# A change to a kernel

A Trainium2 kernel in Tile for eight cores. Each change is traced through the code before it is run; then its result is given, and at the end why.

## The reference

~~~python
import numpy as np
import jax
import jax.numpy as jnp
def _softmax(x, axis=-1):
    return jax.nn.softmax(x, axis=axis)
def _gelu(x):
    return jax.nn.gelu(x, approximate=True)
def _silu(x):
    return jax.nn.silu(x)
def _sigmoid(x):
    return jax.nn.sigmoid(x)
def _layernorm(x, axis=-1, eps=1e-5):
    m = jnp.mean(x, axis=axis, keepdims=True)
    v = jnp.var(x, axis=axis, keepdims=True)
    return (x - m) / jnp.sqrt(v + eps)
def _scatter_add(tgt, idx, src, axis=0):
    return tgt.at[idx].add(src)
def _segment_sum(src, seg, n):
    return jax.ops.segment_sum(src, seg, n)
kernel_name = 'mk_conv_seq_d1_conv_nhwc512_d904c1'
def setup_float32(seed: int = 0):
    np.random.seed(seed)
    _w = jnp.asarray
    def _rec_inputs():
        import jax
        import jax.numpy as jnp
        _gk = jax.random.key(0)
        x = 7.22e-05 + 1 * jax.random.normal(jax.random.fold_in(_gk, 1), (16, 32, 32, 512), jnp.float32)
        return x
    x = _rec_inputs()
    def _L0_conv_setup():
        import jax, jax.numpy as jnp
        import numpy as np
        N_HEADS = 8
        GROUPS = 32
        EPS = 1e-06
        def _group_norm(x, scale, bias):
            B, T, C = x.shape
            xg = x.reshape(B, T, GROUPS, C // GROUPS)
            mean = xg.mean(axis=(1, 3), keepdims=True)
            var = xg.var(axis=(1, 3), keepdims=True)
            xg = (xg - mean) * jax.lax.rsqrt(var + EPS)
            return xg.reshape(B, T, C) * scale + bias
        def _qkv_attention(qkv):
            bs, length, width = qkv.shape
            ch = width // (3 * N_HEADS)
            q, k, v = jnp.split(qkv, 3, axis=-1)
            scale = 1.0 / np.sqrt(np.sqrt(ch))
            q = (q * scale).reshape(bs * N_HEADS, length, ch)
            k = (k * scale).reshape(bs * N_HEADS, length, ch)
            v = v.reshape(bs * N_HEADS, length, ch)
            weight = jnp.einsum('btc,bsc->bts', q, k)
            weight = jax.nn.softmax(weight.astype(jnp.float32), axis=-1).astype(qkv.dtype)
            a = jnp.einsum('bts,bsc->btc', weight, v)
            return a.reshape(bs, length, -1)
        key = jax.random.key(0)
        ks = jax.random.split(key, 4)
        B, H, W, C = (16, 32, 32, 512)
        x = jax.random.normal(ks[0], (B, H, W, C), dtype=jnp.float32)
        norm_scale = jnp.ones((C,), dtype=jnp.float32)
        norm_bias = jnp.zeros((C,), dtype=jnp.float32)
        qkv_w = jax.random.normal(ks[1], (C, 3 * C), dtype=jnp.float32) / np.sqrt(C)
        qkv_b = jax.random.normal(ks[2], (3 * C,), dtype=jnp.float32) * 0.02
        proj_w = jax.random.normal(ks[3], (C, C), dtype=jnp.float32) / np.sqrt(C)
        proj_b = jnp.zeros((C,), dtype=jnp.float32)
        return {'x': x, 'norm_scale': norm_scale, 'norm_bias': norm_bias, 'qkv_w': qkv_w, 'qkv_b': qkv_b, 'proj_w': proj_w, 'proj_b': proj_b}
    _L0_conv_all = _L0_conv_setup()
    _L0_conv_in = {k: v for k, v in _L0_conv_all.items() if k in ('norm_scale', 'norm_bias', 'qkv_w', 'qkv_b', 'proj_w', 'proj_b', )}
    del _L0_conv_all
    return {
        "x": x,
        "L0_conv_norm_scale": _L0_conv_in["norm_scale"],
        "L0_conv_norm_bias": _L0_conv_in["norm_bias"],
        "L0_conv_qkv_w": _L0_conv_in["qkv_w"],
        "L0_conv_qkv_b": _L0_conv_in["qkv_b"],
        "L0_conv_proj_w": _L0_conv_in["proj_w"],
        "L0_conv_proj_b": _L0_conv_in["proj_b"],
    }
def reference_float32(x, L0_conv_norm_scale, L0_conv_norm_bias, L0_conv_qkv_w, L0_conv_qkv_b, L0_conv_proj_w, L0_conv_proj_b):
    import jax
    import jax.numpy as jnp
    def _L0_conv_ref(x, norm_scale, norm_bias, qkv_w, qkv_b, proj_w, proj_b):
        import jax, jax.numpy as jnp
        import numpy as np
        N_HEADS = 8
        GROUPS = 32
        EPS = 1e-06
        def _group_norm(x, scale, bias):
            B, T, C = x.shape
            xg = x.reshape(B, T, GROUPS, C // GROUPS)
            mean = xg.mean(axis=(1, 3), keepdims=True)
            var = xg.var(axis=(1, 3), keepdims=True)
            xg = (xg - mean) * jax.lax.rsqrt(var + EPS)
            return xg.reshape(B, T, C) * scale + bias
        def _qkv_attention(qkv):
            bs, length, width = qkv.shape
            ch = width // (3 * N_HEADS)
            q, k, v = jnp.split(qkv, 3, axis=-1)
            scale = 1.0 / np.sqrt(np.sqrt(ch))
            q = (q * scale).reshape(bs * N_HEADS, length, ch)
            k = (k * scale).reshape(bs * N_HEADS, length, ch)
            v = v.reshape(bs * N_HEADS, length, ch)
            weight = jnp.einsum('btc,bsc->bts', q, k)
            weight = jax.nn.softmax(weight.astype(jnp.float32), axis=-1).astype(qkv.dtype)
            a = jnp.einsum('bts,bsc->btc', weight, v)
            return a.reshape(bs, length, -1)
        b = x.shape[0]
        spatial = x.shape[1:-1]
        c = x.shape[-1]
        xf = x.reshape(b, -1, c)
        h = _group_norm(xf, norm_scale, norm_bias)
        qkv = h @ qkv_w + qkv_b
        h = _qkv_attention(qkv)
        h = h @ proj_w + proj_b
        return (xf + h).reshape(b, *spatial, c)
    def _gn(v, G=32, eps=1e-5):
        B_, H_, W_, C_ = v.shape
        g = v.reshape(B_, H_, W_, G, C_ // G)
        m = jnp.mean(g, axis=(1, 2, 4), keepdims=True)
        s = jnp.var(g, axis=(1, 2, 4), keepdims=True)
        return ((g - m) / jnp.sqrt(s + eps)).reshape(v.shape)
    def _ln_c(v, eps=1e-6):
        m = jnp.mean(v, axis=-1, keepdims=True)
        s = jnp.var(v, axis=-1, keepdims=True)
        return (v - m) / jnp.sqrt(s + eps)
    def _ln_t(v, eps=1e-5):
        m = jnp.mean(v, axis=-1, keepdims=True)
        s = jnp.var(v, axis=-1, keepdims=True)
        return (v - m) / jnp.sqrt(s + eps)
    def _to_tokens(v):
        B_, H_, W_, C_ = v.shape
        return v.reshape(B_, H_ * W_, C_)
    def _from_tokens(t, like):
        return t.reshape(like.shape)
    x = _L0_conv_ref(x, L0_conv_norm_scale, L0_conv_norm_bias, L0_conv_qkv_w, L0_conv_qkv_b, L0_conv_proj_w, L0_conv_proj_b)
    return x
_drawn_inputs = setup_float32
def setup_float32(seed=0):
    import zlib
    import numpy as np
    out = dict(_drawn_inputs(seed))
    spreads = {'L0_conv_norm_scale': (1.0, 0.6),
     'L0_conv_norm_bias': (0.0, 0.1),
     'L0_conv_proj_b': (0.0, 0.1)}
    factors = {'L0_conv_qkv_b': 8.0}
    for name, (base, spread) in spreads.items():
        noise = np.random.default_rng([zlib.crc32(name.encode()), seed]).standard_normal(out[name].shape)
        drawn = base * np.exp(spread * noise) if base else spread * noise
        out[name] = jnp.asarray(drawn.astype(out[name].dtype))
    for name, factor in factors.items():
        out[name] = (out[name] * factor).astype(out[name].dtype)
    return out
def setup_inputs():
    return {k: jnp.asarray(v).astype(jnp.bfloat16) for k, v in setup_float32(0).items()}
def reference(**inputs):
    out = reference_float32(**{k: v.astype(jnp.float32) for k, v in inputs.items()})
    return jax.tree.map(lambda v: v.astype(jnp.bfloat16), out)
~~~

## The kernel

This version passes the check below.

~~~python
import contextlib
import concourse.bass as bass
from concourse import mybir
from concourse.kernels.custom_comms.operand import get_peer_info
from concourse.libnrt import PhysicalAddress, ArmIdentity
BF = mybir.dt.bfloat16
F32 = mybir.dt.float32
ALU = mybir.AluOpType
ACTF = mybir.ActivationFunctionType
ENG = mybir.EngineType
Z_MIN, Z_MAX = 1e-20, 1e20
NH = 16
GP = 3
NS = NH - 3
VW = 66
def input_shard_spec():
    return {"x": (("core_a", "core_b", "hbm"), None, None, None)}
def kernel(tc, ins, outs):
    nc = tc.nc
    x = ins["x"].rearrange("b h w c -> (b h w) c")
    out = outs[0].rearrange("b h w c -> (b h w) c")
    gam, bet = ins["L0_conv_norm_scale"], ins["L0_conv_norm_bias"]
    qkv_w, qkv_b = ins["L0_conv_qkv_w"], ins["L0_conv_qkv_b"]
    proj_w, proj_b = ins["L0_conv_proj_w"], ins["L0_conv_proj_b"]
    halves = [(h, th) for h in range(NS, NH) for th in range(2)]
    stage = nc.dram_tensor("stage", [8, NS, 128, 512], BF)
    stage_s = {u: nc.dram_tensor(f"stage_{u[0]}_{u[1]}", [8, 64, 512], BF) for u in halves}
    with tc.sbuf_pool(name="const", bufs=1) as cp, \
         contextlib.ExitStack() as ps_stack:
        wp = ps_stack.enter_context(tc.sbuf_pool(name="work", bufs=3))
        psS = ps_stack.enter_context(tc.psum_pool(name="psS", bufs=3))
        psF = ps_stack.enter_context(tc.psum_pool(name="psF", bufs=2))
        x_sb = [cp.tile([128, 4, 512], BF, name=f"x{i}") for i in range(4)]
        xb_all = cp.tile([128, NH, 512], BF, name="xb_all")
        xb = [xb_all[:, h] for h in range(NH)]
        wq = cp.tile([128, 4, 1536], BF, name="wq")
        wpj = cp.tile([128, 4, 512], BF, name="wpj")
        prow = cp.tile([16, 128], BF, name="prow")
        prm = cp.tile([128, 16], F32, name="prm")
        mhalf = cp.tile([128, 4], F32, name="mhalf")
        ident = cp.tile([128, 128], BF, name="ident")
        ones = cp.tile([128, 2], BF, name="ones")
        junk = cp.tile([128, 2], F32, name="junk")
        warm = cp.tile([128, 512], BF, name="warm")
        gavg = [cp.tile([128, 128], F32, name=f"gavg{b}") for b in range(2)]
        vb = cp.tile([128, 512], BF, name="vb")
        pb = cp.tile([128, 512], BF, name="pb")
        xT = [cp.tile([128, 4, 1024], BF, name=f"xT{b}") for b in range(2)]
        q_all = cp.tile([128, NH, 8, 128], BF, name="q_all")
        qd = [q_all[:, h] for h in range(NH)]
        k_all = cp.tile([128, NH, 4, 128], BF, name="k_all")
        kT = [k_all[:, h] for h in range(NH)]
        v_all = cp.tile([128, NH, 8, VW], BF, name="v_all")
        v = [v_all[:, h] for h in range(NH)]
        o = [cp.tile([128, 512], BF, name=f"o{h}") for h in range(NS)]
        o_a = cp.tile([128, len(halves) - 1, 256], BF, name="oa")
        o_b = cp.tile([128, 1, 256], BF, name="ob")
        o_s = {u: o_a[:, i, :] for i, u in enumerate(halves[:-1])} | {halves[-1]: o_b[:, 0, :]}
        xs = cp.tile([128, len(halves), 256], BF, name="xs")
        pbs = cp.tile([128, 256], BF, name="pbs")
        rz = cp.tile([128, 2 * NH, 4], F32, name="rz")
        mv = [cp.tile([128, 4, 2], F32, name=f"mv{b}") for b in range(2)]
        ab = [cp.tile([128, 2, 4], F32, name=f"ab{b}") for b in range(2)]
        zok = cp.tile([128, 8 * NH], F32, name="zok")
        zcnt = cp.tile([128, 2], F32, name="zcnt")
        onesf = cp.tile([128, 128], F32, name="onesf")
        mine = cp.tile([16, 16], F32, name="mine")
        every = cp.tile([16, 8, 16], F32, name="every")
        flag = cp.tile([1, 1], F32, name="flag")
        flag_i = cp.tile([1, 1], mybir.dt.int32, name="flag_i")
        st1 = cp.tile([128, 4, 4, 6], F32, name="st1")
        xr = x.rearrange("(g t p) c -> g p t c", t=2, p=128)
        def load_x(eng, i):
            eng.dma_start(out=x_sb[i // 2][:, 2 * (i % 2):2 * (i % 2) + 2, :], in_=xr[i])
        def load_xT(b, t0, t1):
            nc.sync.dma_start_transpose(out=xT[b][:, :, t0:t1], in_=x[b * 1024 + t0:b * 1024 + t1, :])
        wr = qkv_w.rearrange("(k p) n -> p k n", p=128)
        load_x(nc.sync, 0)
        load_x(nc.scalar, 1)
        nc.scalar.dma_start(out=prow[0:4, :], in_=gam.rearrange("(k p) -> k p", p=128))
        nc.scalar.dma_start(out=prow[4:8, :], in_=bet.rearrange("(k p) -> k p", p=128))
        nc.scalar.dma_start(out=prow[8:16, :], in_=qkv_b[0:1024].rearrange("(k p) -> k p", p=128))
        load_x(nc.sync, 2)
        load_x(nc.sync, 3)
        load_xT(0, 0, 128)
        nc.sync.dma_start(out=wq[:, :, 0:512], in_=wr[:, :, 0:512])
        nc.sync.dma_start(out=wq[:, :, 512:1024], in_=wr[:, :, 512:1024])
        load_xT(0, 128, 512)
        load_xT(0, 512, 1024)
        nc.sync.dma_start(out=wq[:, :, 1024:1536], in_=wr[:, :, 1024:1536])
        nc.sync.dma_start(out=vb[:], in_=qkv_b[1024:1536].partition_broadcast(128))
        nc.sync.dma_start(out=pb[:], in_=proj_b[:].partition_broadcast(128))
        load_xT(1, 0, 512)
        load_xT(1, 512, 1024)
        nc.sync.dma_start(out=wpj[:], in_=proj_w.rearrange("(k p) n -> p k n", p=128))
        for i in range(4, 8):
            load_x(nc.sync, i)
        xsr = x[NS * 128:, :].rearrange("(u t) (c n) -> c t u n", t=64, c=2)
        for c in range(2):
            nc.sync.dma_start(out=xs[64 * c:64 * c + 64], in_=xsr[c])
            nc.sync.dma_start(out=pbs[64 * c:64 * c + 64, :], in_=proj_b[256 * c:256 * c + 256].partition_broadcast(64))
        CY = 1.0 / 1.95
        class Clock:
            pe, act, dve = 0.0, 0.0, 0.0
            f_free = [0.0, 0.0]
            f_next = 0
            s_free = [0.0, 0.0, 0.0]
            s_next = 0
            rows = 128
        ck = Clock()
        PJS = 530
        def pe_run(cost, rows, after):
            ck.pe = max(ck.pe, after)
            if rows != ck.rows:
                ck.pe += 109
                ck.rows = rows
            ck.pe += cost
        def f_at():
            return ck.f_free[ck.f_next]
        def f_begin(after=0.0):
            ck.pe = max(ck.pe, after, f_at())
        def pe_step(cost):
            pe_run(cost, 128, 0.0)
        def f_end(dve_cost):
            ck.dve = max(ck.dve, ck.pe + 200) + dve_cost
            ck.f_free[ck.f_next] = ck.dve + 150
            ck.f_next ^= 1
            return ck.dve + 150
        def f_tile(shape, dt):
            return psF.tile(shape, dt, name="F", tag="F")
        def stat_part(i):
            for k in range(2 * (i % 2), 2 * (i % 2) + 2):
                nc.vector.bn_stats(st1[:, k, i // 2, :], xT[1][:, k, (i // 2) * 256:(i // 2) * 256 + 256])
            ck.dve = max(ck.dve, ck.pe) + 660
            yield 20
        def var_of(mean, e2, var):
            nc.scalar.activation(var, mean, ACTF.Square)
            nc.vector.scalar_tensor_tensor(var, e2, 1e-6, var, ALU.add, ALU.subtract)
            nc.vector.tensor_scalar(var, var, 1e-6, None, ALU.max)
        def scale_offset(b, mg, rs):
            nc.vector.tensor_tensor(ab[b][:, 0, :], rs, prm[:, 0:4], ALU.mult)
            nc.vector.tensor_tensor(mg, mg, rs, ALU.mult)
            nc.vector.tensor_tensor(ab[b][:, 1, :], prm[:, 4:8], mg, ALU.subtract)
        def stat_end():
            for k in range(4):
                nc.vector.bn_aggr(mv[1][:, k, :], st1[:, k, :, :])
            m2 = wp.tile([128, 4], F32, name="m2")
            nc.vector.tensor_tensor(m2[:], mv[1][:, :, 0], mv[1][:, :, 0], ALU.mult)
            nc.vector.tensor_tensor(mv[1][:, :, 1], mv[1][:, :, 1], m2[:], ALU.add)
            ck.dve = max(ck.dve, ck.pe) + 1200
            stat_done.append(ck.dve + 200)
            yield 20
        stat_done = []
        def chain1():
            f_begin(stat_done[0])
            gp = f_tile([128, 4, 2], F32)
            nc.tensor.matmul(gp[:], gavg[1][:], mv[1][:], start=True, stop=True)
            gs = cp.tile([128, 4, 2], F32, name="gs1")
            mg = cp.tile([128, 4], F32, name="mg1")
            var = cp.tile([128, 4], F32, name="var1")
            nc.vector.tensor_copy(gs[:], gp[:])
            nc.vector.tensor_tensor(var[:], gs[:, :, 0], gs[:, :, 0], ALU.mult)
            nc.vector.scalar_tensor_tensor(var[:], gs[:, :, 1], 1e-6, var[:], ALU.add, ALU.subtract)
            nc.vector.tensor_scalar(var[:], var[:], 1e-6, None, ALU.max)
            nc.gpsimd.tensor_tensor(var[:], var[:], mhalf[:], ALU.pow)
            nc.vector.tensor_tensor(mg[:], gs[:, :, 0], prm[:, 0:4], ALU.mult)
            late.extend([mg, var])
            pe_step(300)
            f_end(700)
            ck.dve += 1000
            yield 300
        late = []
        def chain1_end():
            scale_offset(1, late[0][:], late[1][:])
            ck.dve += 500
            yield 20
        def normalise(b, k, t0, t1):
            nc.vector.tensor_scalar(xT[b][:, k, t0:t1], xT[b][:, k, t0:t1], ab[b][:, 0, k:k + 1],
                                    ab[b][:, 1, k:k + 1], ALU.mult, ALU.add)
            ck.dve = max(ck.dve, ck.pe) + 160 + (t1 - t0) * 0.3
        def normalise1(k):
            normalise(1, k, 0, 1024)
            yield 20
        def qk_tile(which, h):
            b, t0 = h // 8, (h % 8) * 128
            f_begin()
            ps = f_tile([128, 4, 128], F32)
            order = [(j, k) for j in range(4) for k in range(4)]
            if h == 0:
                order.sort(key=lambda jk: jk[1])
            for i, (j, k) in enumerate(order):
                col = which * 512 + j * 128
                nc.tensor.matmul(ps[:, j, :], wq[:, k, col:col + 128], xT[b][:, k, t0:t0 + 128],
                                 start=(i == 0), stop=(i == 15), skip_group_check=True)
                if i % 4 == 3:
                    pe_step(512 * CY)
                    if i < 15:
                        yield 263
            bias = prm[:, 8 + which * 4:12 + which * 4].unsqueeze(2)
            if which == 1:
                f_end(605)
                for j0, j1 in ((0, 1), (1, 4)) if h == 0 else ((0, 4),):
                    nc.vector.tensor_tensor(kT[h][:, j0:j1, :], ps[:, j0:j1, :],
                                            bias[:, j0:j1].to_broadcast([128, j1 - j0, 128]), ALU.add)
            else:
                q5 = qd[h][:].rearrange("p (j r) t -> p j r t", r=2)
                nc.vector.tensor_tensor(q5[:, :, 0, :], ps[:], bias.to_broadcast([128, 4, 128]), ALU.add)
                f_end(605)
                for d, s in ((64, 0), (0, 64)):
                    nc.vector.tensor_copy(q5[d:d + 64, :, 1, :], q5[s:s + 64, :, 0, :])
                    ck.dve += 210
            if h in qk_half or h == 0:
                qk_done[h] = ck.dve + 150
            qk_half.add(h)
            yield 263
        def v_tile(h):
            b, t0 = h // 8, (h % 8) * 128
            f_begin()
            ps = f_tile([128, 512], F32)
            for k in range(4):
                nc.tensor.matmul(ps[:], xT[b][:, k, t0:t0 + 128], wq[:, k, 1024:1536], start=(k == 0), stop=(k == 3))
                pe_step(512 * CY)
                if k < 3:
                    yield 263
            nc.vector.tensor_tensor(v[h][:, :, 0:64], ps[:].rearrange("p (a c) -> p a c", c=64),
                                    vb[:].rearrange("p (a c) -> p a c", c=64), ALU.add)
            v_done[h] = f_end(605)
            yield 263
        pt, exp_done, qk_done, v_done = {}, {}, {}, {}
        qk_half = set()
        def s_pair(p):
            hh, j = p // 4, p % 4
            h, th = hh // 2, hh % 2
            ps = psS.tile([128, 2, 512], F32, name="S", tag="S")
            for r in range(2):
                qr = qd[h][64 * r:64 * r + 64, 4 * th:4 * th + 4, :]
                if h >= NS:
                    qr = qd[h][64 * r:64 * r + 64].rearrange("p (j b) t -> p b j t", b=2)[:, :, :, 64 * th:64 * th + 64]
                nc.tensor.matmul(ps[:, r, :], kT[h][64 * r:64 * r + 64, j, :], qr, start=True, stop=True)
            if j == 0:
                pt[hh] = wp.tile([128, 4, 2, 512], BF, name="pt", bufs=4)
            nc.scalar.activation(pt[hh][:, j, :, :], ps[:], ACTF.Exp, scale=0.125)
            pe_run(512 * CY, 64, ck.s_free[ck.s_next])
            ck.act = max(ck.act, ck.pe + 200) + 905
            exp_done[p] = ck.s_free[ck.s_next] = ck.act + 150
            ck.s_next = (ck.s_next + 1) % 3
        a_t, aT_t, a_s = {}, {}, {}
        tr_ready, pj_ready = {}, {}
        def av_at(hh, j=3):
            return max(exp_done[4 * hh + j], f_at(), v_done[hh // 2])
        def av_mm(ps, hh, j):
            h = hh // 2
            for r in range(2):
                for tt in range(4):
                    c = (((tt ^ r) & 1) * 2 + tt // 2 if h >= NS else tt ^ r) * 128
                    nc.tensor.matmul(ps[:, tt, 0:65], pt[hh][:, j, r, c:c + 128], v[h][:, 2 * j + r, 0:65],
                                     start=(j == 0 and r == 0 and tt == 0), stop=(j == 3 and r == 1 and tt == 3),
                                     skip_group_check=True)
        def av_norm(ps, hh):
            h, th = hh // 2, hh % 2
            if h >= NS:
                a = a_s[h, th] = wp.tile([128, 4, 64], BF, name="as", bufs=5)
            else:
                if th == 0:
                    a_t[h] = wp.tile([128, 8, 64], BF, name="a", bufs=6)
                a = a_t[h][:, 4 * th:4 * th + 4, :]
            nc.vector.reciprocal(rz[:, hh, :].unsqueeze(2), ps[:, :, 64:65])
            nc.vector.tensor_tensor(a[:], ps[:, :, 0:64], rz[:, hh, :].unsqueeze(2).to_broadcast([128, 4, 64]), ALU.mult)
        def av_half(hh):
            f_begin(av_at(hh))
            ps = f_tile([128, 4, 128], F32)
            for j in range(4):
                av_mm(ps, hh, j)
                pe_step(8 * 33.4)
                if j < 3:
                    yield 0
            av_norm(ps, hh)
            done = f_end(555)
            if hh >= 2 * NS:
                tr_ready[hh // 2, hh % 2] = done
            elif hh % 2:
                tr_ready[hh // 2] = done
            yield 0
        def trs_mm(u, ps, copy):
            av = a_s.pop(u)[:].rearrange("p a c -> p (a c)")
            for m in range(2):
                nc.tensor.transpose(ps[:, m, :], av[:, m * 128:(m + 1) * 128], ident[:])
            aT_t[u] = wp.tile([128, 4, 64], BF, name="aTs", bufs=3)
            copy(aT_t[u][:], ps[:].rearrange("p m (j t) -> p (m j) t", j=2))
        def pjs_mm(u, ps):
            at = aT_t.pop(u)
            for k in range(4):
                for c in range(2):
                    nc.tensor.matmul(ps[64 * c:64 * c + 64, :], at[:, k, :], wpj[:, k, 256 * c:256 * c + 256],
                                     start=(k == 0), stop=(k == 3), skip_group_check=True)
            nc.vector.tensor_tensor(o_s[u], ps[:], xs[:, halves.index(u), :], ALU.add)
        def trs_tile(u):
            f_begin(tr_ready[u])
            trs_mm(u, f_tile([128, 2, 128], BF), nc.vector.tensor_copy)
            pe_step(131)
            pj_ready[u] = f_end(210)
            yield 131
        def pjs_tile(u):
            f_begin(pj_ready[u])
            pjs_mm(u, f_tile([128, 256], F32))
            pe_step(PJS)
            f_end(340)
            yield PJS
        def last_check(i, hs):
            rzf = rz[:, hs, :].rearrange("p a b -> p (a b)")
            ok = zok[:, hs.start * 4:hs.stop * 4]
            nc.vector.tensor_scalar(ok, rzf, Z_MIN, None, ALU.is_ge)
            nc.vector.scalar_tensor_tensor(ok, rzf, Z_MAX, ok, ALU.is_le, ALU.mult, accum_out=zcnt[:, i:i + 1])
        def finish_last():
            L = 2 * NH - 1
            av = psS.tile([128, 4, 128], F32, name="avl", tag="S")
            for j in range(4):
                av_mm(av, L, j)
            av_norm(av, L)
            last_check(0, slice(0, L))
            last_check(1, slice(L, L + 1))
            for th in range(2):
                trs_mm((NH - 1, th), psS.tile([128, 2, 128], BF, name="trl", tag="S"), nc.scalar.copy)
            for th in range(2):
                pjs_mm((NH - 1, th), f_tile([128, 256], F32))
            cnt = psS.tile([128, 16], F32, name="cnt", tag="S")
            for i in range(2):
                nc.tensor.matmul(cnt[:], onesf[:], zcnt[:, i:i + 1].to_broadcast([128, 16]), start=(i == 0), stop=(i == 1))
            nc.scalar.copy(mine[:], cnt[0:16, :])
        def tr_tile(hs):
            f_begin(tr_ready[hs[-1]])
            ps = f_tile([128, len(hs), 4, 128], BF)
            for i, h in enumerate(hs):
                av = a_t.pop(h)[:].rearrange("p a c -> p (a c)")
                for k in range(4):
                    nc.tensor.transpose(ps[:, i, k, :], av[:, k * 128:(k + 1) * 128], ident[:])
                pe_step(512 * CY)
            aT = wp.tile([128, 2, 4, 128], BF, name="aT", bufs=3)
            nc.vector.tensor_copy(aT[:, 0:len(hs)], ps[:])
            done = f_end(70 + 270 * len(hs))
            for i, h in enumerate(hs):
                aT_t[h] = aT[:, i]
                pj_ready[h] = done
            yield 263 * len(hs)
        def pj_tile(h):
            f_begin(pj_ready[h])
            ps = f_tile([128, 512], F32)
            at = aT_t.pop(h)
            for k in range(4):
                nc.tensor.matmul(ps[:], at[:, k, :], wpj[:, k, :], start=(k == 0), stop=(k == 3))
                pe_step(512 * CY)
                if k < 3:
                    yield 263
            nc.vector.tensor_tensor(o[h][:], ps[:], xb[h][:], ALU.add)
            f_end(605)
            yield 263
        def xb_tile(h):
            nc.gpsimd.tensor_tensor(xb[h][:], x_sb[h // 4][:, h % 4, :], pb[:], ALU.add)
        with tc.manual_schedule(engines={ENG.PE, ENG.Activation, ENG.DVE, ENG.Pool}):
            nc.vector.memset(warm[:], 0.0)
            nc.vector.memset(ones[:], 1.0)
            nc.scalar.activation(junk[:, 0:1], ones[:, 0:1], ACTF.Sqrt)
            nc.gpsimd.memset(ident[:], 1.0)
            nc.gpsimd.affine_select(out=ident[:], in_=ident[:], compare_op=ALU.is_equal, fill=0.0, base=0,
                                    pattern=[[-1, 128]], channel_multiplier=1)
            for b, n in ((0, 16 * 1024.0), (1, 16.0)):
                nc.gpsimd.memset(gavg[b][:], 1.0 / n)
                g3 = gavg[b][:].rearrange("p (a c) -> p a c", c=16)
                nc.gpsimd.affine_select(out=g3, in_=g3, compare_op=ALU.is_ge, fill=0.0, base=0,
                                        pattern=[[-16, 8], [0, 16]], channel_multiplier=1)
                nc.gpsimd.affine_select(out=g3, in_=g3, compare_op=ALU.is_ge, fill=0.0, base=15,
                                        pattern=[[16, 8], [0, 16]], channel_multiplier=-1)
            nc.gpsimd.memset(mhalf[:], -0.5)
            for h in range(8):
                nc.gpsimd.memset(v[h][:, :, 64:66], 1.0)
            wps = psF.tile([128, 512], F32, name="wps", tag="F")
            for i in range(5):
                nc.tensor.matmul(wps[:], warm[:, 0:128], warm[:], start=True, stop=True)
            prow_ps = f_tile([128, 16], BF)
            gram = psS.tile([128, 2, 512], F32, name="gram", tag="S")
            def gram_part(tb):
                for k in range(4):
                    xk = x_sb[tb // 4][:, tb % 4, k * 128:(k + 1) * 128]
                    nc.tensor.matmul(gram[:, 0, k * 128:(k + 1) * 128], xk, xk, start=(tb == 0 and k == 0),
                                     stop=(tb == 7 and k == 3), skip_group_check=True)
                    nc.tensor.matmul(gram[:, 1, k:k + 1], xk, ones[:, 0:1], start=(tb == 0 and k == 0),
                                     stop=(tb == 7 and k == 3), skip_group_check=True)
            for tb in range(8):
                gram_part(tb)
            nc.tensor.transpose(prow_ps[:], prow[:], ident[0:16, 0:16])
            wps = psS.tile([128, 512], F32, name="wps1", tag="S")
            for i in range(4):
                nc.tensor.matmul(wps[:], warm[:, 0:128], warm[:], start=True, stop=True)
            dscr = wp.tile([128, 4, 128], BF, name="dscr")
            for k in range(4):
                nc.vector.scalar_tensor_tensor(dscr[:, k, :], gram[:, 0, k * 128:(k + 1) * 128], 1.0, ident[:],
                                               ALU.mult, ALU.mult, accum_out=mv[0][:, k, 1:2])
            nc.vector.tensor_copy(mv[0][:, :, 0], gram[:, 1, 0:4])
            nc.vector.tensor_copy(prm[:], prow_ps[:])
            gp = psS.tile([128, 4, 2], F32, name="gp", tag="S")
            nc.tensor.matmul(gp[:], gavg[0][:], mv[0][:], start=True, stop=True)
            wps = psS.tile([128, 512], F32, name="wps2", tag="S")
            for i in range(5):
                nc.tensor.matmul(wps[:], warm[:, 0:128], warm[:], start=True, stop=True)
            mg = cp.tile([128, 4], F32, name="mg0")
            var = cp.tile([128, 4], F32, name="var0")
            var_of(gp[:, :, 0], gp[:, :, 1], var[:])
            nc.vector.tensor_tensor(mg[:], gp[:, :, 0], prm[:, 0:4], ALU.mult)
            nc.scalar.activation(var[:], var[:], ACTF.Sqrt)
            nc.vector.reciprocal(var[:], var[:])
            scale_offset(0, mg[:], var[:])
            for k in range(4):
                normalise(0, k, 0, 128)
            nc.scalar.activation(junk[:, 1:2], ones[:, 0:1], ACTF.Exp)
            def qk_part(ps, which, j0, j1):
                order = [(j, k) for k in range(4) for j in range(j0, j1)]
                if which:
                    order.sort()
                for i, (j, k) in enumerate(order):
                    col = which * 512 + j * 128
                    nc.tensor.matmul(ps[:, j - j0, :], wq[:, k, col:col + 128], xT[0][:, k, 0:128], start=(i == 0),
                                     stop=(i == len(order) - 1), skip_group_check=True)
            def q_evac(ps, j0, j1):
                q5 = qd[0][:].rearrange("p (j r) t -> p j r t", r=2)[:, j0:j1]
                nc.vector.tensor_tensor(q5[:, :, 0, :], ps[:], prm[:, 8 + j0:8 + j1].unsqueeze(2).to_broadcast([128, j1 - j0, 128]),
                                        ALU.add)
                for d, s in ((64, 0), (0, 64)):
                    nc.vector.tensor_copy(q5[d:d + 64, :, 1, :], q5[s:s + 64, :, 0, :])
            q01 = f_tile([128, 2, 128], F32)
            qk_part(q01, 0, 0, 2)
            k0 = psS.tile([128, 1, 128], F32, name="k0", tag="S")
            qk_part(k0, 1, 0, 1)
            k123 = f_tile([128, 3, 128], F32)
            qk_part(k123, 1, 1, 4)
            q_evac(q01, 0, 2)
            nc.scalar.activation(kT[0][:, 0, :], k0[:, 0, :], ACTF.Identity, bias=prm[:, 12:13])
            nc.vector.tensor_tensor(kT[0][:, 1:4, :], k123[:], prm[:, 13:16].unsqueeze(2).to_broadcast([128, 3, 128]), ALU.add)
            qk_half.add(0)
            qk_done[0] = 0.0
            s_pair(0)
            q23 = f_tile([128, 2, 128], F32)
            qk_part(q23, 0, 2, 4)
            s_pair(1)
            s_pair(2)
            q_evac(q23, 2, 4)
            for k in range(4):
                normalise(0, k, 128, 1024)
            for f in range(0, 3):
                xb_tile(f)
            ck.pe = 1700.0
            ck.rows = 64
            ck.dve = 4500.0
            ck.f_free = [1000.0, 2000.0]
            fill = []
            for i in range(8):
                fill.append((14 + 2 * i, 20, stat_part, (i,)))
            fill.append((35, 20, stat_end, ()))
            fill.append((38, 300, chain1, ()))
            fill.append((40, 20, chain1_end, ()))
            for k in range(4):
                fill.append((41 + k, 20, normalise1, (k,)))
            for h in range(NH):
                if h:
                    fill.append((h * 8 - 3, 1050, qk_tile, (0, h)))
                    fill.append((h * 8 - 1, 1050, qk_tile, (1, h)))
                fill.append((h * 8 + 4, 1050, v_tile, (h,)))
                if h < NH - 4:
                    if h % 2:
                        fill.append((min(101, h * 8 + 19), 526, tr_tile, ((h - 1, h),)))
                    fill.append((min(103 + h % 2 * 3, h * 8 + 22), 1050, pj_tile, (h,)))
                elif h < NS:
                    fill.append((h * 8 + 13 - h % 2, 263, tr_tile, ((h,),)))
                    fill.append((h * 8 + 15 - h % 2, 1050, pj_tile, (h,)))
                elif h < NH - 1:
                    for th in range(2):
                        fill.append((h * 8 + 3 + 2 * th, 131, trs_tile, ((h, th),)))
                        fill.append((h * 8 + 4 + 2 * th, PJS, pjs_tile, ((h, th),)))
            fill.sort(key=lambda f: f[0])
            fill_xb = list(range(3, NH))
            chain_fns = (stat_part, stat_end, chain1, chain1_end, normalise1)
            def ready(f):
                chain = [g for g in fill if g[2] in chain_fns]
                if chain and (f[2] in chain_fns and f is not chain[0] or f[2] in (qk_tile, v_tile) and f[3][-1] >= 8):
                    return 1e18
                if f[2] is chain1:
                    return stat_done[0] if stat_done else 1e18
                if f[2] is tr_tile:
                    return tr_ready.get(f[3][0][-1], 1e18)
                if f[2] is trs_tile:
                    return tr_ready.get(f[3][0], 1e18)
                if f[2] in (pj_tile, pjs_tile):
                    return pj_ready.get(f[3][0], 1e18)
                return 0.0
            credit, avq, hh_next, p0, job = 1500.0, [], 0, GP, None
            while p0 < 128 or job or avq and avq[0] < 2 * NH - 1 or fill:
                force = [f for f in fill if f[2] is qk_tile and f[3][1] * 8 <= p0 + GP - 1]
                s_at = None
                if p0 < 128 and not force and len(avq) <= 2 and (p0 + GP - 1) // 8 in qk_done or p0 >= 126 and p0 < 128:
                    s_at = max(ck.s_free[(ck.s_next + i) % 3] - 263 * i for i in range(GP))
                    s_at = max(s_at, qk_done[min(127, p0 + GP - 1) // 8])
                hungry = p0 >= 96 and ck.act < ck.pe + 500
                if s_at is not None and s_at <= ck.pe + 20 and (credit <= 0 or hungry):
                    what = 'S'
                elif job:
                    what = 'J'
                else:
                    av = None
                    if avq and avq[0] < 2 * NH - 1:
                        need = [f for f in fill if f[2] is v_tile and f[3][0] == avq[0] // 2]
                        if need:
                            force = force or need
                        else:
                            av = av_at(avq[0])
                    chain = [f for f in fill if f[2] in chain_fns]
                    if force and chain and force[0][3][-1] >= 8:
                        force = chain
                    cand = None
                    urgent = [f for f in fill if f[2] in (trs_tile, pjs_tile) and ready(f) <= ck.pe + 100]
                    for f in urgent + (force[:1] or fill):
                        if f[2] in (stat_part, stat_end, chain1_end, normalise1):
                            at = max(ck.pe, ck.dve - 1000, ready(f))
                        else:
                            at = max(f_at(), ready(f))
                        if at < 1e17 and (cand is None or at < cand[0] - 1):
                            cand = (at, f)
                            if at <= ck.pe:
                                break
                    opts = []
                    if av is not None:
                        opts.append((max(av, ck.pe + 20), 0, 'A'))
                    if cand:
                        opts.append((max(cand[0], ck.pe + 20), -1 if cand[1][2] is pjs_tile or cand[1][2] is trs_tile and p0 >= 126 or cand[1][3] == ((NS, 1),) and cand[1][2] is pjs_tile else 1 if credit > 0 or force else 3, 'F'))
                    if s_at is not None:
                        opts.append((max(s_at, ck.pe + 20), 2, 'S'))
                    what = min(opts)[2]
                    if what == 'A':
                        job = av_half(avq.pop(0))
                    elif what == 'F':
                        fill.remove(cand[1])
                        job = cand[1][2](*cand[1][3])
                if what != 'S':
                    cost = next(job, None)
                    if cost is None:
                        job = None
                    else:
                        credit -= cost
                    continue
                for p in range(p0, min(128, p0 + GP)):
                    s_pair(p)
                if fill_xb:
                    xb_tile(fill_xb.pop(0))
                    if not fill_xb:
                        nc.gpsimd.tensor_tensor(xs[:], xs[:], pbs[:].unsqueeze(1).to_broadcast([128, len(halves), 256]), ALU.add)
                if p0 == 3:
                    for h in range(8, NH):
                        nc.gpsimd.memset(v[h][:, :, 64:66], 1.0)
                    nc.gpsimd.memset(onesf[:], 1.0)
                p0 += GP
                credit, cum = 0.0, 0.0
                for f in fill:
                    cum += f[1]
                    credit = max(credit, cum / max(1, (f[0] - p0) // GP + 1))
                credit = max(credit, cum / max(1, (128 - p0) / GP + 1))
                while 4 * hh_next + 3 < min(p0, 128):
                    avq.append(hh_next)
                    hh_next += 1
            finish_last()
            ps_stack.close()
        group = [list(range(8))]
        outr = out.rearrange("(r h p) c -> r h p c", r=8, p=128)
        shared = [stage[:], *[stage_s[u][:] for u in halves], every[:]]
        with tc.collective(replica_groups=group, shared_outs=shared, sems=NS + len(halves) + 1) as cc:
            def send_half(u):
                i = halves.index(u)
                sem = cc.sems[NS + i]
                h, th = u
                if rank == 0:
                    cc.wait_inc(sem, 2 * inc, acquire=[stage_s[u][:]])
                    nc.sync.dma_start(out=outr[1:8, h, 64 * th:64 * th + 64, :], in_=stage_s[u][1:8])
                else:
                    for c in range(2):
                        cc.remote_dma(stage_s[u][rank][:, 256 * c:256 * c + 256], o_s[u][64 * c:64 * c + 64, :], remote_sem=sem,
                                      pid=peer.peer_pid, routing_id=peer.peer_routing_id, dma_engine_mask=peer.peer_dma_mask)
            def store_halves(tile, i0, n):
                o_r = outr[0].rearrange("h (b t) (c n) -> c t (h b) n", b=2, c=2)[:, :, 2 * NS + i0:2 * NS + i0 + n, :]
                for c in range(2):
                    nc.sync.dma_start(out=o_r[c], in_=tile[64 * c:64 * c + 64])
            n = len(halves)
            stores = {halves[2]: (o_a[:, 0:2], 0, 2), halves[-2]: (o_a[:, 2:], 2, n - 3), halves[-1]: (o_b, n - 1, 1)}
            for arm in tc.SwitchCoreId(engines=[ENG.Pool, ENG.SP]):
                rank, base, inc, peer = _route(arm)
                if rank == 0:
                    cc.wait_entry_barrier(synchronizes=shared)
                for h in range(NS):
                    if rank == 0:
                        nc.sync.dma_start(out=out[h * 128:(h + 1) * 128, :], in_=o[h][:])
                        cc.wait_inc(cc.sems[h], inc, acquire=[stage[:, h]])
                        nc.sync.dma_start(out=outr[1:8, h], in_=stage[1:8, h])
                    else:
                        cc.remote_dma(stage[rank, h], o[h][:], remote_sem=cc.sems[h], pid=peer.peer_pid,
                                      routing_id=peer.peer_routing_id, dma_engine_mask=peer.peer_dma_mask)
                for u in halves:
                    if rank == 0 and u in stores:
                        store_halves(*stores[u])
                    send_half(u)
            flag_sem = cc.sems[NS + len(halves)]
            cc.remote_dma_broadcast_einops(every[:], mine[:], remote_sem=flag_sem, repeat="R p f -> S p R f")
            cc.wait_inc(flag_sem, 16, acquire=[every[:]])
        nc.vector.tensor_reduce(flag[:], every[0:1, :, :], mybir.AxisListType.XY, ALU.min)
        nc.vector.tensor_scalar(flag_i[:], flag[:], 128.0 * 8 * NH - 0.5, None, ALU.is_ge)
        good = nc.values_load(flag_i[0:1, 0:1], min_val=0, max_val=1)
        with tc.If(good == 0, preferred_fallthrough_block=False):
            stage_f = nc.dram_tensor("stage_f", [8, NH, 128, 512], BF)
            with tc.sbuf_pool(name="safe", bufs=2) as sp, \
                 tc.psum_pool(name="safe_s", bufs=1) as fps, \
                 tc.psum_pool(name="safe_t", bufs=1) as fpt:
                o_f = sp.tile([128, NH, 512], BF, name="of", bufs=1)
                with tc.For_i(0, NH, 1) as h:
                    one = bass.ds(h, 1)
                    kh = sp.tile([128, 1, 512], BF, name="fk")
                    vh = sp.tile([128, 1, 8, VW], BF, name="fv")
                    qh = sp.tile([128, 1, 1024], BF, name="fq")
                    nc.scalar.copy(kh[:], k_all[:, one].rearrange("p h j s -> p h (j s)"))
                    nc.scalar.copy(vh[:], v_all[:, one])
                    nc.scalar.copy(qh[:], q_all[:, one].rearrange("p h b t -> p h (b t)"))
                    a = sp.tile([128, 8, 64], BF, name="fa")
                    with tc.For_i(0, 4, 1) as t2:
                        q2 = sp.tile([128, 1, 2, 128], BF, name="fq2")
                        nc.scalar.copy(q2[:], qh[:, 0, :].rearrange("p (u b t) -> p u b t", u=4, b=2)[:, bass.ds(t2, 1)])
                        for t in range(2):
                            sc = fps.tile([128, 2, 512], F32, name="fsc")
                            for r in range(2):
                                half = slice(64 * r, 64 * r + 64)
                                nc.tensor.matmul(sc[:, r, :], q2[half, 0, t ^ r, :], kh[half, 0, :], start=True, stop=True)
                            mx = sp.tile([128, 1], F32, name="fmx")
                            nc.vector.tensor_reduce(mx[:], sc[:], mybir.AxisListType.XY, ALU.max)
                            nc.vector.tensor_scalar(mx[:], mx[:], -0.125, None, ALU.mult)
                            pr = sp.tile([128, 2, 4, 128], BF, name="fpr")
                            z = sp.tile([128, 1], F32, name="fz")
                            nc.scalar.activation(pr[:].rearrange("p r j s -> p r (j s)"), sc[:], ACTF.Exp, bias=mx[:],
                                                 scale=0.125, accum_out=z[:])
                            pps = fpt.tile([128, 8, 128], BF, name="fpps")
                            for i in range(8):
                                nc.tensor.transpose(pps[:, i, :], pr[:, i // 4, i % 4, :], ident[:])
                            pT = sp.tile([128, 8, 128], BF, name="fpT")
                            nc.vector.tensor_copy(pT[:], pps[:])
                            aps = fpt.tile([128, 64], F32, name="faps")
                            for i in range(8):
                                nc.tensor.matmul(aps[:], pT[:, i, :], vh[:, 0, 2 * (i % 4) + i // 4, 0:64], start=(i == 0),
                                                 stop=(i == 7))
                            nc.vector.reciprocal(z[:], z[:])
                            nc.vector.tensor_scalar(a[:].rearrange("p (u b) c -> p u b c", b=2)[:, bass.ds(t2, 1), t, :],
                                                    aps[:].unsqueeze(1), z[:, 0:1], None, ALU.mult)
                    tps = fpt.tile([128, 4, 128], BF, name="ftps")
                    for k in range(4):
                        nc.tensor.transpose(tps[:, k, :], a[:, 2 * k:2 * k + 2, :].rearrange("p a c -> p (a c)"), ident[:])
                    aT = sp.tile([128, 4, 128], BF, name="faT")
                    nc.vector.tensor_copy(aT[:], tps[:])
                    ops = fpt.tile([128, 512], F32, name="fops")
                    for k in range(4):
                        nc.tensor.matmul(ops[:], aT[:, k, :], wpj[:, k, :], start=(k == 0), stop=(k == 3))
                    nc.vector.tensor_tensor(o_f[:, one, :], ops[:].unsqueeze(1), xb_all[:, one, :], ALU.add)
                with tc.collective(replica_groups=group, shared_outs=[stage_f[:]], sems=1, stream="safe") as cc:
                    for arm in tc.SwitchCoreId(engines=[ENG.Pool, ENG.SP]):
                        rank, base, inc, peer = _route(arm)
                        if rank == 0:
                            cc.wait_entry_barrier(synchronizes=[stage_f[:]])
                            nc.sync.dma_start(out=outr[0].rearrange("h p c -> p h c"), in_=o_f[:])
                            cc.wait_inc(cc.sems[0], inc, acquire=[stage_f[:]])
                            nc.sync.dma_start(out=outr[1:8], in_=stage_f[1:8])
                        else:
                            cc.remote_dma(stage_f[rank].rearrange("h p c -> p h c"), o_f[:], remote_sem=cc.sems[0], pid=peer.peer_pid,
                                          routing_id=peer.peer_routing_id, dma_engine_mask=peer.peer_dma_mask)
def _route(arm):
    rank = arm.logical % 8
    base = arm.logical - rank
    inc = sum(bin(get_peer_info(_pa(base + r), arm.pa).peer_dma_mask).count("1") for r in range(1, 8)) if rank == 0 else 0
    return rank, base, inc, get_peer_info(arm.pa, _pa(base)) if rank else None
def _pa(logical):
    for k in range(128):
        a = ArmIdentity(k, n=128)
        if a.logical == logical:
            return a.pa
    raise KeyError(logical)
~~~

## The check

Each version is built for the chip and then run in the instruction-level simulator with its race detector on. The run must end, and the outputs must be finite and agree with the reference within bounds. A version can fail by a data race, a semaphore race, a deadlock, NaN or inf, wrong values, a read of memory that it has not written, or a refusal by the build. The simulator fills memory that was never written with NaN and refuses most reads of bytes that still belong to an earlier tile. Tile gives a tile its slot at its first write; tiles of one tag take their slots in the order in which the code first writes them, while other ready work may be reordered; a deadlock over slots is found when the kernel is built.

## Change 1, to the kernel above

~~~diff
--- before.py
+++ after.py
@@ -86,8 +86,8 @@
         nc.sync.dma_start(out=wq[:, :, 0:512], in_=wr[:, :, 0:512])
         nc.sync.dma_start(out=wq[:, :, 512:1024], in_=wr[:, :, 512:1024])
         load_xT(0, 128, 512)
+        nc.sync.dma_start(out=wq[:, :, 1024:1536], in_=wr[:, :, 1024:1536])
         load_xT(0, 512, 1024)
-        nc.sync.dma_start(out=wq[:, :, 1024:1536], in_=wr[:, :, 1024:1536])
         nc.sync.dma_start(out=vb[:], in_=qkv_b[1024:1536].partition_broadcast(128))
         nc.sync.dma_start(out=pb[:], in_=proj_b[:].partition_broadcast(128))
         load_xT(1, 0, 512)
@@ -170,6 +170,7 @@
             ck.dve += 1000
             yield 300
         late = []
+        norm_rest = [0, 1, 2, 3]
         def chain1_end():
             scale_offset(1, late[0][:], late[1][:])
             ck.dve += 500
@@ -183,6 +184,8 @@
             yield 20
         def qk_tile(which, h):
             b, t0 = h // 8, (h % 8) * 128
+            while h >= 3 and norm_rest:
+                normalise(0, norm_rest.pop(0), 384, 1024)
             f_begin()
             ps = f_tile([128, 4, 128], F32)
             order = [(j, k) for j in range(4) for k in range(4)]
@@ -215,6 +218,8 @@
             yield 263
         def v_tile(h):
             b, t0 = h // 8, (h % 8) * 128
+            while h >= 3 and norm_rest:
+                normalise(0, norm_rest.pop(0), 384, 1024)
             f_begin()
             ps = f_tile([128, 512], F32)
             for k in range(4):
@@ -444,12 +449,12 @@
             s_pair(2)
             q_evac(q23, 2, 4)
             for k in range(4):
-                normalise(0, k, 128, 1024)
+                normalise(0, k, 128, 384)
             for f in range(0, 3):
                 xb_tile(f)
             ck.pe = 1700.0
             ck.rows = 64
-            ck.dve = 4500.0
+            ck.dve = 3500.0
             ck.f_free = [1000.0, 2000.0]
             fill = []
             for i in range(8):
@@ -547,6 +552,8 @@
                     continue
                 for p in range(p0, min(128, p0 + GP)):
                     s_pair(p)
+                if norm_rest and p0 > 3:
+                    normalise(0, norm_rest.pop(0), 384, 1024)
                 if fill_xb:
                     xb_tile(fill_xb.pop(0))
                     if not fill_xb:
~~~

### Trace

1. Hunks in order.
 - The sync queue issues the `wq[:, :, 1024:1536]` load before `load_xT(0, 512, 1024)` instead of after it.
 - New Python list `norm_rest = [0, 1, 2, 3]`.
 - `qk_tile` and `v_tile` drain that list when h >= 3, each pop issuing `normalise(0, k, 384, 1024)` on the Vector engine.
 - The prologue normalises columns 128:384 instead of 128:1024.
 - `ck.dve` starts at 3500.
 - The S branch pops one entry when p0 > 3.
 No pool, tag, shape or semaphore changes; `xT[0]`, `ab[0]` and the Vector stream are touched.

2. Load swap. Does anything need the old order? Destinations are `wq` columns 1024:1536 and `xT[0]` columns 512:1024, which are disjoint, and both sources are inputs. The Trainium skill warns that transposing DMAs on two streams corrupt each other; every `load_xT` uses `nc.sync`, so there is one stream, and a plain load between transposes needs nothing. First readers, `v_tile(0)` and the deferred normalise, wait for the landed data by their tile dependencies. Closed.

3. Coverage of `xT[0]`. Per k: prologue 0:128, then 128:384, then 384:1024 from the list. The union is 0:1024 with no overlap, so no column is scaled twice. `pop(0)` yields 0, 1, 2, 3 once each, whichever of the three sites takes it.

4. Are raw columns ever read?
 - h=0: reads 0:128, ready.
 - h=1: 128:256; h=2: 256:384, both in the prologue range.
 - h=3: 384:512, the first deferred column. Both generators run `while h >= 3 and norm_rest:` before `f_begin()` and the first matmul, so all four calls precede in program order.
 - h=7: 896:1024, covered by the list being empty or by the same loop.
 - h>=8: reads `xT[1]`; a drain there would be harmless.
 `v_tile(3)` before `qk_tile(0, 3)` is also covered. `gram_part` reads `x_sb`, and `stat_part` reads `xT[1]`. Closed by the loop line in both functions.

5. S-branch trips. At p0=3, `p0 > 3` is false. At p0=6, 9, 12, 15 one pop each gives k=0..3, unless a drain came earlier. At p0=18 the list is empty. A pop may fall inside a suspended `qk_tile(0, 2)`, whose matmuls read 256:384; the write is to 384:1024, so it is disjoint. If the dependency were tracked coarsely, the chain would run forward only: earlier matmul, normalise, later matmul.

6. Operands. `normalise` reads `ab[0][:, 0, k:k + 1]` and `ab[0][:, 1, k:k + 1]`. Is `ab[0]` overwritten before the late call? `scale_offset(0, ...)` writes it in the prologue; `chain1_end` calls `scale_offset(1, ...)`, writing `ab[1]`. Both pointer scalars are F32 and all operands start at partition 0. Input and output are the same bf16 pattern, 630 columns over [128], so the in-place form has exactly equal ranges. Legal.

7. Could the Vector queue block? The deferred call waits for the two transposes that cover 384:512 and 512:1024, and for `ab[0]`. DMA loads depend on no compute here. In the drain path it stands before a new F tile, and a job finishes before the next begins, so evacuation of earlier F tiles is already issued. No cycle.

8. The planner. Changed `ck.dve` values alter the emitted order. Does it still respect dependencies? `av_at` is reached only when no `v_tile` remains in `fill`; qk, transpose and projection choices use `ready`. `chain1_end` reads `late[0]`, and it is in `chain_fns`. While a stat entry remains, that entry is earlier in `fill`, so `chain1_end` is not `chain[0]` and `ready` returns 1e18 for it. After `stat_end`, `chain1` waits for `stat_done`, up to about 1400 later than `ck.pe`, while `chain1_end` still gets 1e18 from `ready`, as `chain1` is before it in `fill`. So `chain1_end` cannot be chosen before `chain1`, whatever other entry, A or S choice is there.

9. Does the change reach the stat entries? Four calls add about 349 each to `ck.dve`, near 1400 in total, against 1000 removed from the start plus shorter prologue work. The pops are at p0 6 to 15, while the stat entries have deadlines 14 to 35, so their displacement should have faded by then. The full clock cannot be run by hand; a shifted order stays an open possibility, not a finding. The same holds for `pt` and `a` slot pressure, where the `len(avq) <= 2` gate is unchanged.

10. Weighing. No value, race or ordering fault was found. The riskiest new access is the first read of `xT[0]` 384:512 in head 3, closed by `while h >= 3 and norm_rest:` ahead of the matmuls. What remains is a planner order that shifts so that a slot cycle forms, which would surface at build. The forecast is a pass.

Verdict before the run: it passes the check (chance of passing: 86 in 100).

### Result

The version passed the check.

## Why change 1 passed

A near version gave wrong values:

~~~text
AssertionError: relative error 5.672685e-02 > 2e-2
assert 0.05672684967624849 < 0.02
~~~

From that version to this one:

~~~diff
--- before.py
+++ after.py
@@ -171,4 +171,5 @@
             yield 300
         late = []
+        norm_rest = [0, 1, 2, 3]
         def chain1_end():
             scale_offset(1, late[0][:], late[1][:])
@@ -184,4 +185,6 @@
         def qk_tile(which, h):
             b, t0 = h // 8, (h % 8) * 128
+            while h >= 3 and norm_rest:
+                normalise(0, norm_rest.pop(0), 384, 1024)
             f_begin()
             ps = f_tile([128, 4, 128], F32)
@@ -216,4 +219,6 @@
         def v_tile(h):
             b, t0 = h // 8, (h % 8) * 128
+            while h >= 3 and norm_rest:
+                normalise(0, norm_rest.pop(0), 384, 1024)
             f_begin()
             ps = f_tile([128, 512], F32)
@@ -548,6 +553,6 @@
                 for p in range(p0, min(128, p0 + GP)):
                     s_pair(p)
-                if 6 <= p0 < 18:
-                    normalise(0, (p0 - 6) // GP, 384, 1024)
+                if norm_rest and p0 > 3:
+                    normalise(0, norm_rest.pop(0), 384, 1024)
                 if fill_xb:
                     xb_tile(fill_xb.pop(0))
~~~

The weak place is head 3. The prologue now normalises `xT[0]` only to column 384, while `qk_tile` and `v_tile` of head 3 read 384:512. Tile orders a read and a write as the code emits them, so a matmul emitted ahead of the write legally reads raw x. The planner fixes that order, and an entry's deadline is no lower bound: `qk_tile` (0, 3) has deadline 21 but may be picked sooner, as `ready` returns 0.0 for it.

What keeps it right is `while h >= 3 and norm_rest:` at the head of both generators. It runs on the job's first `next`, directly after selection and before any matmul. The shared list with `pop(0)` makes each k happen once, so the S branch cannot repeat a drained slice.

The near version had only `if 6 <= p0 < 18:`, with k = `(p0 - 6) // GP`; k=3 came at p0=15, whatever tiles had already been emitted. Its run ended finite, with relative error 5.672685e-02 against 2e-2. Both versions make the four calls once each, so the lines that differ change only when the calls are emitted: some head 3 (or later) matmuls were emitted before their slice was normalised. The message does not show which tile and which k. The deciding rule, that dependencies follow emission order, comes from the tool's stated behaviour and the code.

On a chip. No chip run of this version is shown, and a pass in the simulator leaves that open.

The trace in hindsight. The forecast was right; step 4 decided it, with step 3's once-only pops.
Step 6, "630 columns": 1024 − 384 = 640. Step 9, "about 349 each": 160 + 640 × 0.3 = 352, so four add 1408. Its "plus shorter prologue work" is also wrong for the planner: `ck.dve = 3500.0` comes after the prologue's `normalise` calls and overwrites what they added, so only the 1000 counts.
Step 8, "only when no `v_tile` remains in `fill`": the test is only for that head, `f[3][0] == avq[0] // 2`. Also "up to about 1400 later than `ck.pe`": `stat_done` is 1400 past `max(ck.dve, ck.pe)`, so more when `ck.dve` leads.
Steps 8 and 9 left the planner order open, the clock not run by hand; the pass settles, for this build, that no slot cycle formed.

To carry over. When a one-time preparation of a buffer is split and deferred into a planned schedule, check that the missing part is emitted before every consumer's read, and that no part is emitted twice; a loop counter or deadline does not ensure it.
